# A change to a kernel

A Trainium2 kernel in Tile. Each change is traced through the code before it is run; then its result is given, and at the end why.

## The inputs

From the reference program:

~~~python
kernel_name = 'mk_conv_seq_d2_conv_nhwc128_c3e75e'
~~~

The reference program's inputs, by name, type and shape:

~~~text
x: float32 [8, 128, 128, 128]
L0_conv_w_qkv: float32 [128, 384]
L0_conv_w_out: float32 [128, 128]
L0_conv_b_out: float32 [128]
L0_conv_gamma: float32 [128]
L0_conv_beta: float32 [128]
L1_conv_Win: float32 [128, 512]
L1_conv_conv_w: float32 [256, 1, 3, 3]
L1_conv_conv_b: float32 [256]
L1_conv_Wxproj: float32 [256, 10]
L1_conv_dt_weight: float32 [4, 256, 8]
L1_conv_A_log: float32 [1024, 1]
L1_conv_D_param: float32 [1024]
L1_conv_dt_bias: float32 [1024]
L1_conv_gamma: float32 [256]
L1_conv_beta: float32 [256]
L1_conv_Wout: float32 [256, 128]
~~~

## The kernel

This version passes the check below.

~~~python
from contextlib import ExitStack, contextmanager
import concourse.bass as bass
import concourse.tile as tile
from concourse import mybir
from concourse.masks import make_identity
from concourse._compat import with_exitstack
F32 = mybir.dt.float32
BF16 = mybir.dt.bfloat16
AF = mybir.ActivationFunctionType
ALU = mybir.AluOpType
AX = mybir.AxisListType
PSUM = bass.MemoryType.PSUM
DRAM = bass.MemoryType.DRAM
P = 128
B = 8
H = W = 128
L = H * W
NH, HD = 4, 32
NC2 = 2
R = 8
K = 4
GW = 4
GN = GW * H
NG = W // GW
BK = 4
LATER = 1
CH = 1024
CW = CH // H
NCH = L // CH
EPS0 = 1e-3
EPS1 = 1e-5
NAT, TURN = 0, 1
def split3(nc, parts, x):
    for j in range(3):
        nc.vector.tensor_copy(parts[j], x)
        if j < 2:
            nc.vector.tensor_tensor(x, x, parts[j], ALU.subtract)
def pipeline(n, stages):
    for t in range(n + max(lag for lag, _ in stages)):
        for lag, stage in stages:
            if 0 <= t - lag < n:
                stage(t - lag)
def deepest_first(*stages):
    return [(i, s) for i, s in reversed(list(enumerate(stages)))]
@contextmanager
def in_order(tc):
    bb = tc.nc.cur_bb
    first = len(bb.bb.instructions)
    yield
    assert tc.nc.cur_bb is bb
    info = mybir.DependencyInfo(mybir.DependencyClass.NoSync, mybir.DependencyReason.DATA)
    last = {}
    for i in bb.bb.instructions[first:]:
        if i.engine in last:
            tc.add_manual_dep(i, last[i.engine].name, info, reason="in_order")
        last[i.engine] = i
@with_exitstack
def layer0(ctx: ExitStack, tc, xT, w_qkv, w_out, b_out, gamma, beta, win, x1, zs):
    nc = tc.nc
    const = ctx.enter_context(tc.tile_pool(name="l0c", bufs=1))
    wp = ctx.enter_context(tc.tile_pool(name="l0w", bufs=2))
    sm = ctx.enter_context(tc.tile_pool(name="l0s", bufs=4))
    ps = ctx.enter_context(tc.tile_pool(name="l0p", bufs=6, space=PSUM))
    psc = ctx.enter_context(tc.tile_pool(name="l0pc", bufs=1, space=PSUM))
    ident = const.tile([P, P], F32, name="ident")
    make_identity(nc, ident)
    ones = const.tile([P, P], F32, name="ones")
    nc.vector.memset(ones, 1.0)
    half = const.tile([P, GW], F32, name="half")
    nc.vector.memset(half, -0.5)
    wq = const.tile([P, 3 * P], F32, name="wq")
    nc.sync.dma_start(wq, w_qkv)
    wz = const.tile([P, NC2 * P], F32, name="wz")
    nc.sync.dma_start(wz, win[:, NC2 * P :])
    wo = const.tile([P, P], F32, name="wo")
    nc.sync.dma_start(wo, w_out)
    bb = const.tile([P, GW, P], F32, name="bb")
    for i in range(GW):
        nc.sync.dma_start(bb[:, i, :], b_out.to_broadcast([P, P]))
    gb = const.tile([P, 2], F32, name="gb")
    nc.sync.dma_start(gb[:, 0:1], gamma)
    nc.sync.dma_start(gb[:, 1:2], beta)
    mean = const.tile([P, 2], F32, name="mean")
    nc.vector.tensor_reduce(mean[:, 0:1], wo, AX.X, ALU.add)
    nc.vector.tensor_reduce(mean[:, 1:2], bb[:, 0, :], AX.X, ALU.add)
    nc.vector.tensor_scalar(mean, mean, 1.0 / P, None, ALU.mult)
    nc.vector.tensor_scalar(wo, wo, mean[:, 0:1], None, ALU.subtract)
    nc.vector.tensor_scalar(bb, bb, mean[:, 1:2], None, ALU.subtract)
    xs = [const.tile([P, W, H], F32, name=f"x{i}") for i in range(2)]
    vts, ctxs = [], []
    for i in range(3):
        vt = const.tile([P, GW, P + 1], F32, name=f"vt{i}")
        nc.vector.memset(vt[:, :, P : P + 1], 1.0)
        vts.append(vt)
    for i in range(2):
        cn = const.tile([P, P], F32, name=f"ctxn{i}")
        nc.vector.memset(cn, 0.0)
        ctxs.append(cn)
    total = const.tile([P, P + 1], F32, name="total")
    pc = psc.tile([P, P + 1], F32, name="pc")
    pm = psc.tile([P, 2, P], F32, name="pmx")
    def group(b, g):
        return xs[b % 2][:, g * GW : (g + 1) * GW, :]
    def load(b, pieces=range(8)):
        for i in pieces:
            s = slice(16 * i, 16 * i + 16)
            nc.sync.dma_start(xs[b % 2][:, s, :], xT[b, :, s, :])
    def gate(b):
        turned = b % K >= 2
        more = b + 2 < B
        for g in range(NG):
            v = group(b, g)
            if turned:
                v = wp.tile([P, GW, P], F32, name="v", tag="o", bufs=3)
                nc.vector.tensor_copy(
                    v, xs[b % 2].rearrange("p w h -> p h w")[:, g * GW : (g + 1) * GW, :]
                )
            for c in range(NC2):
                pz = ps.tile([P, GW, P], F32, name="pz", tag="ps")
                nc.tensor.matmul(pz, wz[:, c * P : c * P + P], v, start=True, stop=True)
                z = wp.tile([P, GW, P], F32, name="z", tag="k", bufs=7)
                nc.scalar.activation(z, pz, AF.Silu)
                nc.sync.dma_start(zs[b, c][:, g * GN : g * GN + GN], z.rearrange("p w h -> p (w h)"))
            if more and not turned and g % 4 == 3:
                load(b + 2, [g // 4])
        if more and turned:
            load(b + 2)
    def context(b):
        ks, pks, ms, runs, scales = {}, {}, {}, {}, {}
        def key(g):
            pk = ps.tile([P, GW, P], F32, name="pk", tag="ps")
            nc.tensor.matmul(pk, wq[:, P : 2 * P], group(b, g), start=True, stop=True)
            ks[g] = k = wp.tile([P, GW, P], F32, name="k", tag="k", bufs=7)
            nc.scalar.copy(k, pk)
            pks[g] = pk
        def larger(g):
            pk = pks.pop(g)
            j, i = divmod(g, BK)
            if i == 1:
                runs[j] = run = wp.tile([P, GW, P], F32, name="run")
                nc.vector.tensor_tensor(run, pk, ks[g - 1], ALU.max)
            elif i > 1:
                nc.vector.tensor_tensor(runs[j], pk, runs[j], ALU.max)
            if i == BK - 1:
                run = runs[j]
                nc.vector.tensor_tensor(run[:, 0:2], run[:, 0:2], run[:, 2:4], ALU.max)
                nc.vector.tensor_tensor(run[:, 0], run[:, 0], run[:, 1], ALU.max)
        def fold(g):
            j, i = divmod(g, BK)
            if i < BK - 1:
                return
            run = runs.pop(j)
            turned = ps.tile([P, P], F32, name="pmt", tag="ps")
            nc.tensor.transpose(turned, run[:, 0, :], ident)
            ms[j] = m = sm.tile([P, 1], F32, name="m")
            nc.vector.tensor_reduce(m, turned, AX.X, ALU.max)
            if j:
                nc.vector.tensor_tensor(m, m, ms[j - 1], ALU.max)
                scales[j] = a = sm.tile([P, 1], F32, name="a")
                nc.vector.tensor_tensor(a, ms.pop(j - 1), m, ALU.subtract)
            runs[j] = dg = sm.tile([P, P], F32, name="dg", bufs=2)
            nc.vector.tensor_scalar(dg, ident, m, None, ALU.mult)
        def spread(g):
            j, i = divmod(g, BK)
            if i == BK - 1:
                nc.tensor.matmul(pm[:, j % 2, :], ones, runs.pop(j), start=True, stop=True)
                if j:
                    nc.scalar.activation(scales[j], scales[j], AF.Exp)
        def value(g):
            pv = ps.tile([P, GW, P], F32, name="pv", tag="ps")
            nc.tensor.matmul(pv, wq[:, 2 * P : 3 * P], group(b, g), start=True, stop=True)
            nc.scalar.copy(vts[g % 3][:, :, 0:P], pv)
        def subtract(g):
            mb = pm[:, g // BK % 2 : g // BK % 2 + 1, :]
            nc.vector.tensor_tensor(ks[g], ks[g], mb.to_broadcast([P, GW, P]), ALU.subtract)
        def raise_to(g):
            nc.scalar.activation(ks[g], ks[g], AF.Exp)
        def add(g):
            k = ks.pop(g)
            j, n = divmod(g, BK)
            for i in range(GW):
                nc.tensor.matmul(
                    pc, k[:, i, :], vts[g % 3][:, i, :],
                    start=(n == 0 and i == 0), stop=(n == BK - 1 and i == GW - 1),
                )
            if n < BK - 1:
                return
            if j:
                nc.vector.scalar_tensor_tensor(total, total, scales.pop(j), pc, ALU.mult, ALU.add)
            else:
                nc.vector.tensor_copy(total, pc)
            if g == NG - 1:
                rs = sm.tile([P, 1], F32, name="rs")
                nc.vector.reciprocal(rs, total[:, P : P + 1])
                for h in range(NH):
                    s = slice(HD * h, HD * h + HD)
                    nc.vector.tensor_scalar(
                        ctxs[b % 2][s, s], total[s, s], rs[s, :], HD**-0.5, ALU.mult, ALU.mult
                    )
        return key, larger, fold, spread, value, subtract, raise_to, add
    def attend(b):
        cn = ctxs[b % 2]
        qs, gs, os, vs, ys = {}, {}, {}, {}, {}
        def query(g):
            pq = ps.tile([P, GW * NH, HD], F32, name="pq", tag="ps")
            nc.tensor.matmul(pq, wq[:, 0:P], group(b, g), start=True, stop=True)
            qm = sm.tile([P, GW * NH, 1], F32, name="qm")
            nc.vector.tensor_reduce(qm, pq, AX.X, ALU.max)
            qs[g] = q = wp.tile([P, GW * NH, HD], F32, name="q", bufs=3)
            nc.vector.tensor_tensor(q, pq, qm.to_broadcast([P, GW * NH, HD]), ALU.subtract)
        def exponent(g):
            nc.scalar.activation(qs[g], qs[g], AF.Exp)
        def normalize(g):
            q = qs[g]
            t = sm.tile([P, GW * NH, 1], F32, name="qs")
            nc.vector.tensor_reduce(t, q, AX.X, ALU.add)
            nc.vector.reciprocal(t, t)
            nc.gpsimd.tensor_tensor(q, q, t.to_broadcast([P, GW * NH, HD]), ALU.mult)
        def through_wo(g):
            q = qs.pop(g).rearrange("p (w n) d -> p w (n d)", w=GW)
            pg = ps.tile([P, GW, P], F32, name="pg", tag="ps")
            for i in range(GW):
                nc.tensor.matmul(pg[:, i, :], q[:, i, :], wo, start=True, stop=True)
            gs[g] = gt = wp.tile([P, GW, P], F32, name="gt")
            nc.scalar.copy(gt, pg)
        def through_context(g):
            po = ps.tile([P, GW, P], F32, name="po", tag="ps")
            nc.tensor.matmul(po, cn, gs.pop(g), start=True, stop=True)
            os[g] = o = wp.tile([P, GW, P], F32, name="o", bufs=3)
            nc.vector.tensor_tensor(o, po, bb, ALU.add)
            vs[g] = sq = wp.tile([P, GW, P], F32, name="sq")
            nc.scalar.activation(sq, o, AF.Square)
        def variance(g):
            var = sm.tile([P, GW], F32, name="var")
            nc.vector.tensor_reduce(var, vs[g], AX.X, ALU.add)
            vs[g] = var
        def scale(g):
            var = vs[g]
            nc.gpsimd.tensor_scalar(var, var, 1.0 / P, EPS0, ALU.mult, ALU.add)
            rstd = sm.tile([P, GW, 1], F32, name="rstd")
            nc.gpsimd.tensor_tensor(rstd[:, :, 0], var, half, ALU.pow)
            vs[g] = d = wp.tile([P, GW, P], F32, name="d")
            i3 = ident.rearrange("p (o c) -> p o c", o=1)
            nc.gpsimd.tensor_tensor(
                d, i3.to_broadcast([P, GW, P]), rstd.to_broadcast([P, GW, P]), ALU.mult
            )
        def turn(g):
            o, d = os.pop(g), vs.pop(g)
            ys[g] = pt = ps.tile([P, GW, P], F32, name="pt", tag="ps")
            for i in range(GW):
                nc.tensor.matmul(pt[:, i, :], o[:, i, :], d[:, i, :], start=True, stop=True)
        def finish(g):
            y = wp.tile([P, GW, P], F32, name="x1t")
            nc.scalar.activation(y, ys.pop(g), AF.Identity, bias=gb[:, 1:2], scale=gb[:, 0:1])
            xg = group(b, g)
            nc.gpsimd.tensor_tensor(xg, y, xg, ALU.add)
            if g % 2 == 1:
                t = xs[b % 2][:, (g - 1) * GW : (g + 1) * GW, :].rearrange("p w h -> p (w h)")
                nc.sync.dma_start(x1[b][:, (g - 1) * GN : (g + 1) * GN], t)
        return query, exponent, normalize, through_wo, through_context, variance, scale, turn, finish
    def image(b):
        key = larger = fold = spread = value = subtract = raise_to = add = None
        query = exponent = normalize = through_wo = through_context = None
        variance = scale = turn = finish = None
        later = LATER if b >= 0 else 0
        if b + 1 < B:
            key, larger, fold, spread, value, subtract, raise_to, add = context(b + 1)
        if b >= 0:
            (query, exponent, normalize, through_wo, through_context, variance, scale, turn,
             finish) = attend(b)
        def at(stage, g):
            if stage is not None and 0 <= g < NG:
                stage(g)
        for t in range(later + NG + BK + 2):
            a = t - later
            at(scale, t - 2)
            at(finish, t - 3)
            at(query, t)
            at(through_wo, t - 1)
            at(exponent, t)
            at(subtract, a - BK - 1)
            at(raise_to, a - BK - 1)
            at(key, a)
            at(normalize, t)
            at(fold, a - 1)
            at(value, a - BK - 1)
            at(larger, a)
            at(through_context, t - 1)
            at(add, a - BK - 2)
            at(turn, t - 2)
            at(spread, a - 1)
            at(variance, t - 1)
            if t == 0 and b > 0:
                gate(b - 1)
    with in_order(tc):
        load(0)
        load(1)
        for b in range(-1, B):
            image(b)
        gate(B - 1)
@with_exitstack
def layer1_front(ctx: ExitStack, tc, x1, win, conv_w, conv_b, wxp, d_par, ubs, xds, xps, gts, gs):
    nc = tc.nc
    const = ctx.enter_context(tc.tile_pool(name="l1c", bufs=1))
    big = ctx.enter_context(tc.tile_pool(name="l1b", bufs=1))
    wp = ctx.enter_context(tc.tile_pool(name="l1w", bufs=3))
    pa = ctx.enter_context(tc.tile_pool(name="l1pa", bufs=2, space=PSUM))
    pj = ctx.enter_context(tc.tile_pool(name="l1pj", bufs=1, space=PSUM))
    pm = ctx.enter_context(tc.tile_pool(name="l1pm", bufs=2, space=PSUM))
    ON_PE = ((1, -1), (1, 1))
    ON_ACT = ((-1, -1), (-1, 0), (-1, 1))
    ON_DVE = ((0, -1), (0, 0), (0, 1), (1, 0))
    def tap(dw, dh):
        return 3 * (dh + 1) + dw + 1
    ident = const.tile([P, P], F32, name="ident1")
    make_identity(nc, ident)
    one3 = const.tile([3, P], BF16, name="one3")
    nc.vector.memset(one3, 1.0)
    cw = const.tile([P, NC2, 9], F32, name="cw")
    nc.sync.dma_start(cw, conv_w.rearrange("(c p) t -> p c t", p=P))
    cb = const.tile([P, NC2], F32, name="cb")
    nc.sync.dma_start(cb, conv_b.rearrange("(c p) o -> p (c o)", p=P))
    wx = const.tile([P, NC2, 32], F32, name="wx")
    nc.vector.memset(wx, 0.0)
    nc.sync.dma_start(wx[:, :, 0 : R + 2], wxp.rearrange("(c p) r -> p c r", p=P))
    bsel = const.tile([P, 2, P], F32, name="bsel")
    for hf in range(2):
        nc.vector.tensor_copy(bsel[:, hf, :], ident[:, 32 * hf + R : 32 * hf + R + 1].to_broadcast([P, P]))
    sd = const.tile([P, K, NC2], F32, name="sd")
    nc.sync.dma_start(sd, d_par.rearrange("(k c p) o -> p k (c o)", p=P, c=NC2))
    wi = const.tile([P, NC2, P], F32, name="wi")
    nc.sync.dma_start(wi, win[:, 0 : NC2 * P].rearrange("p (c m) -> p c m", c=NC2))
    wt = const.tile([P, len(ON_PE), NC2, P], F32, name="wt")
    ones = wp.tile([P, P], F32, name="ones1", tag="tb", bufs=4)
    nc.vector.memset(ones, 1.0)
    for j, d in enumerate(ON_PE):
        for c in range(NC2):
            dg = wp.tile([P, P], F32, name="dg1", tag="tb", bufs=4)
            nc.vector.tensor_scalar(dg, ident, cw[:, c, tap(*d) : tap(*d) + 1], None, ALU.mult)
            p = pm.tile([P, P], F32, name="pw", tag="m")
            nc.tensor.matmul(p, ones, dg, start=True, stop=True)
            nc.vector.tensor_tensor(wt[:, j, c, :], wi[:, c, :], p, ALU.mult)
    xins, xbs, xdt = [], [], []
    for i in range(2):
        xi = const.tile([P, CW + 1, H + 2], F32, name=f"xi{i}")
        nc.gpsimd.memset(xi, 0.0)
        xins.append(xi)
        xb = const.tile([P, NC2, CW + 2, H + 2], F32, name=f"xb{i}")
        nc.gpsimd.memset(xb, 0.0)
        xbs.append(xb)
        xd = const.tile([P, 512], F32, name=f"xd{i}")
        nc.gpsimd.memset(xd, 0.0)
        xdt.append(xd)
    ures = big.tile([P, NC2, L], F32, name="ures")
    uturn = ures.rearrange("p c (w h) -> p c h w", h=H)
    inner = slice(1, H + 1)
    N = B * NCH
    SEQ = (4, 6, 5, 7, 0, 1, 2, 3)
    def place_of(n):
        return SEQ[n // NCH % B], n % NCH
    accs, sums, pxs, prs, pbs, gls, dus = {}, {}, {}, {}, {}, {}, {}
    def load(n):
        b, g = place_of(n)
        x = xins[n % 2]
        cols = CW + 1 if g < NCH - 1 else CW
        src = x1[b].rearrange("c (w h) -> c w h", h=H)[:, g * CW : g * CW + cols, :]
        nc.sync.dma_start(x[:, 0:cols, inner], src)
        if g == NCH - 1:
            nc.gpsimd.memset(x[:, CW, :], 0.0)
    def project(n, c):
        pxs[n, c] = px = pj.tile([P, CW, H], F32, name="pxb", tag="pj")
        for hf in range(2):
            nc.tensor.matmul(
                px[:, hf * 4 : hf * 4 + 4, :], wi[:, c, :], xins[n % 2][:, hf * 4 : hf * 4 + 4, inner],
                start=True, stop=True,
            )
    def place(n, c):
        g = n % NCH
        xb, old = xbs[n % 2], xbs[(n - 1) % 2]
        nc.scalar.copy(xb[:, c, 1 : CW + 1, inner], pxs.pop((n, c)))
        if g == 0:
            nc.gpsimd.memset(xb[:, c, 0, :], 0.0)
        else:
            nc.scalar.copy(old[:, c, CW + 1, inner], xb[:, c, 1, inner])
            nc.scalar.copy(xb[:, c, 0, inner], old[:, c, CW, inner])
        if g == NCH - 1:
            nc.gpsimd.memset(xb[:, c, CW + 1, :], 0.0)
    def at(n, c, dw, dh):
        return xbs[n % 2][:, c, 1 + dw : 1 + dw + CW, 1 + dh : 1 + dh + H]
    def taps_pe(n, c):
        accs[n, c] = acc = pa.tile([P, CW, H], F32, name="acc", tag="acc")
        for hf in range(2):
            s = slice(hf * 4, hf * 4 + 4)
            for j, (dw, dh) in enumerate(ON_PE):
                x = xins[n % 2][:, hf * 4 + dw : hf * 4 + dw + 4, 1 + dh : 1 + dh + H]
                nc.tensor.matmul(acc[:, s, :], wt[:, j, c, :], x, start=(j == 0), stop=(j == len(ON_PE) - 1))
    def taps_act(n, c):
        for j, d in enumerate(ON_ACT):
            if j:
                t = wp.tile([P, CW, H], F32, name="tap", tag="tb", bufs=4)
            else:
                t = wp.tile([P, CW, H], F32, name="tap", tag="ta", bufs=2)
            nc.scalar.activation(t, at(n, c, *d), AF.Copy, scale=cw[:, c, tap(*d) : tap(*d) + 1])
            if j:
                nc.gpsimd.tensor_tensor(sums[n, c], sums[n, c], t, ALU.add)
            else:
                sums[n, c] = t
    def taps_dve(n, c):
        acc = accs[n, c]
        nc.vector.tensor_tensor(acc, sums.pop((n, c)), acc, ALU.add)
        for d in ON_DVE:
            nc.vector.scalar_tensor_tensor(
                acc, at(n, c, *d), cw[:, c, tap(*d) : tap(*d) + 1], acc, ALU.mult, ALU.add
            )
    def silu(n, c):
        g = n % NCH
        u = ures[:, c, g * CH : g * CH + CH]
        nc.scalar.activation(u, accs.pop((n, c)).rearrange("p w h -> p (w h)"), AF.Silu, bias=cb[:, c : c + 1])
    def rows(n):
        g = n % NCH
        prs[n] = p = pm.tile([2 * 32, 512], F32, name="pr", tag="m")
        for c in range(NC2):
            for hf in range(2):
                u = ures[:, c, g * CH + hf * 512 : g * CH + hf * 512 + 512]
                nc.tensor.matmul(p[32 * hf : 32 * hf + 32, :], wx[:, c, :], u, start=(c == 0), stop=(c == NC2 - 1))
    def keep_rows(n):
        b, g = place_of(n)
        t = xdt[n % 2]
        nc.scalar.copy(t[0:64, :], prs.pop(n))
        for hf in range(2):
            s = slice(g * CH + hf * 512, g * CH + hf * 512 + 512)
            nc.sync.dma_start(xds[b][:, s], t[32 * hf : 32 * hf + R + 2, :])
    def spread(n, hf):
        pbs[n, hf] = p = pm.tile([P, 1, 512], F32, name="pb", tag="m")
        nc.tensor.matmul(p[:, 0, :], bsel[:, hf, :], xdt[n % 2], start=True, stop=True)
    def by_b(n):
        b, g = place_of(n)
        dst = ubs[b, NAT].rearrange("c p l -> p c l")
        for hf in range(2):
            s = slice(g * CH + hf * 512, g * CH + hf * 512 + 512)
            u = ures[:, :, s]
            nc.vector.tensor_tensor(u, u, pbs.pop((n, hf)).to_broadcast([P, NC2, 512]), ALU.mult)
            nc.sync.dma_start(dst[:, :, s], u)
    def sums_at(n, c):
        b, g = place_of(n)
        i = NCH - 1 - g if b // 2 % 2 == 1 else g
        if b >= 4:
            return gts[b % 2, c, :, i].rearrange("p e q -> p (e q)")
        return gs[b % 2, c][:, i * CH : i * CH + CH]
    def load_sum(n, c):
        b, g = place_of(n)
        if b // 2 != 2:
            gls[n, c] = gl = wp.tile([P, CH], F32, name="gl", tag="d", bufs=2)
            if b // 2 == 0:
                nc.sync.dma_start(gl.rearrange("p (e q) -> p e q", e=NCH), gts[b % 2, c, :, :, g])
            else:
                nc.sync.dma_start(gl, sums_at(n, c))
    def sum_d(n):
        b, g = place_of(n)
        s = b // 2
        for c in range(NC2):
            t = wp.tile([P, CH], F32, name="du", tag="tb", bufs=4)
            u, dst = ures[:, c, g * CH : g * CH + CH], t
            if s >= 2:
                u = u.rearrange("p (w i h) -> p w i h", w=CW, h=8)
                dst = t.rearrange("p (i w h) -> p w i h", w=CW, h=8)
            nc.scalar.activation(dst, u, AF.Copy, scale=sd[:, s, c : c + 1])
            if s == 0:
                gl = gls.pop((n, c)).rearrange("p (e h) -> p h e", h=8)
                tw = t.rearrange("p (w h) -> p w h", w=CW)
                nc.gpsimd.tensor_tensor(tw, tw, gl, ALU.add)
            elif s != 2:
                gl = gls.pop((n, c))
                nc.gpsimd.tensor_tensor(gl, gl, t[:, ::-1] if s % 2 == 1 else t, ALU.add)
                t = gl
            dus[n, c] = t
    def store_sum(n, c):
        nc.sync.dma_start(sums_at(n, c), dus.pop((n, c)))
    half = (R + 2) // 2
    xws = {}
    def load_rows(b, i):
        r = slice(i * half, i * half + half)
        xws[b, i] = x = wp.tile([P, half, H], F32, name="xw", tag="tc", bufs=2)
        nc.sync.dma_start(x, xds[b].rearrange("r (w h) -> w r h", h=H)[:, r, :])
    def split(b, i):
        r = slice(i * half, i * half + half)
        x = xws.pop((b, i))
        pt = pj.tile([P, half, P], F32, name="ptx", tag="pj")
        for j in range(half):
            nc.tensor.transpose(pt[:, j, :], x[:, j, :], ident)
        y = wp.tile([P, half, W], F32, name="xh", tag="tc", bufs=2)
        nc.scalar.copy(y, pt)
        for order, v in ((TURN, y), (NAT, x)):
            q = wp.tile([P, 3, half, P], BF16, name="parts", tag="tb", bufs=4)
            split3(nc, [q[:, j] for j in range(3)], v)
            dst = xps[b, order].rearrange("j r (a e) -> a j r e", e=P)
            for j in range(3):
                nc.sync.dma_start(dst[:, j, r, :], q[:, j])
    def turn(dst):
        for c in range(NC2):
            for i in range(NCH):
                k = NCH * c + i
                t = wp.tile([P, CW, W], F32, name="turned", tag="tc" if k % 3 == 2 else "tb", bufs=2 if k % 3 == 2 else 4)
                copy = nc.scalar.copy if k % 5 in (1, 3) else nc.vector.tensor_copy
                copy(t, uturn[:, c, i * CW : i * CW + CW, :])
                nc.sync.dma_start(dst[c][:, i * CH : i * CH + CH], t.rearrange("p h w -> p (h w)"))
    def step(n):
        live, then, later, before = 0 <= n < N, 0 <= n + 1 < N, 0 <= n + 2 < N, 1 <= n <= N
        b, g = place_of(n)
        if live:
            taps_dve(n, 0)
        if before:
            keep_rows(n - 1)
        if then:
            project(n + 1, 1)
            place(n + 1, 1)
        if live:
            taps_pe(n, 1)
        if later:
            load(n + 2)
        if before:
            for c in range(NC2):
                store_sum(n - 1, c)
        if live:
            for c in range(NC2):
                load_sum(n, c)
        if before:
            for hf in range(2):
                spread(n - 1, hf)
        if before and g == 0:
            by_b(n - 1)
            turn(ubs[place_of(n - 1)[0], TURN])
        if then:
            taps_act(n + 1, 0)
        if live:
            silu(n, 0)
        if then:
            taps_pe(n + 1, 0)
        if later:
            project(n + 2, 0)
        if live:
            taps_dve(n, 1)
        if then:
            taps_act(n + 1, 1)
        if before and g != 0:
            by_b(n - 1)
        if live:
            silu(n, 1)
        if later:
            place(n + 2, 0)
        if live:
            rows(n)
            sum_d(n)
        if n >= NCH and g in (1, 2):
            split(place_of(n - NCH)[0], g - 1)
        if n >= NCH and g in (0, 1):
            load_rows(place_of(n - NCH)[0], g)
    with in_order(tc):
        for n in range(-2, N + 1):
            step(n)
        for i in range(2):
            if i == 1:
                load_rows(SEQ[-1], 1)
            split(SEQ[-1], i)
@with_exitstack
def layer1_scan(ctx: ExitStack, tc, ubs, xps, zs, gs, dtw, dtb, a_log, gamma, beta, w_out, out):
    nc = tc.nc
    const = ctx.enter_context(tc.tile_pool(name="l2c", bufs=1))
    big = ctx.enter_context(tc.tile_pool(name="l2b", bufs=1))
    wp = ctx.enter_context(tc.tile_pool(name="l2w", bufs=3))
    sm = ctx.enter_context(tc.tile_pool(name="l2s", bufs=4))
    px = ctx.enter_context(tc.tile_pool(name="l2px", bufs=3, space=PSUM))
    pe = ctx.enter_context(tc.tile_pool(name="l2pe", bufs=1, space=PSUM))
    dram = ctx.enter_context(tc.tile_pool(name="l2d", bufs=1, space=DRAM))
    tc.strict_bb_all_engine_barrier()
    sa = const.tile([P, K, NC2], F32, name="sa")
    nc.sync.dma_start(sa, a_log.rearrange("(k c p) o -> p k (c o)", p=P, c=NC2))
    nc.scalar.activation(sa, sa, AF.Exp)
    nc.vector.tensor_scalar(sa, sa, -1.0, None, ALU.mult)
    D2 = 2 * P
    wparts = dram.tile([3, R, K, D2], BF16, name="wparts")
    bparts = dram.tile([3, K, D2], BF16, name="bparts")
    for dst, src, rows in ((wparts, dtw.rearrange("k r d -> r k d"), R), (bparts, dtb.rearrange("o (k d) -> o k d", d=D2), 1)):
        x = wp.tile([rows, K, D2], F32, name="w32", tag="sp", bufs=3)
        nc.sync.dma_start(x, src)
        q = wp.tile([rows, 3, K, D2], BF16, name="w16", tag="ub", bufs=4)
        split3(nc, [q[:, j] for j in range(3)], x)
        for j in range(3):
            if rows == 1:
                nc.sync.dma_start(dst[j : j + 1], q[:, j])
            else:
                nc.sync.dma_start(dst[j], q[:, j])
    NR = R + 2
    half = const.tile([P, GW, 2], F32, name="half2")
    nc.vector.memset(half, -0.5)
    rws, dws = [], []
    for i in range(3):
        t = const.tile([P, CH], BF16, name=f"rows{i}")
        nc.gpsimd.memset(t, 0.0)
        nc.gpsimd.memset(t[64:96, :], 1.0)
        rws.append(t)
    for i in range(2):
        t = const.tile([P, D2], BF16, name=f"dtw{i}")
        nc.gpsimd.memset(t, 0.0)
        dws.append(t)
    csel = const.tile([P, P], BF16, name="csel")
    nc.gpsimd.memset(csel, 0.0)
    nc.gpsimd.memset(csel[96:99, :], 1.0)
    wg = const.tile([P, NC2, P], F32, name="wg")
    nc.sync.dma_start(wg, w_out.rearrange("(c p) m -> p c m", p=P))
    gb = const.tile([P, 2, NC2], F32, name="gb2")
    nc.sync.dma_start(gb[:, 0, :], gamma.rearrange("(c p) o -> p (c o)", p=P))
    nc.sync.dma_start(gb[:, 1, :], beta.rearrange("(c p) o -> p (c o)", p=P))
    means = wp.tile([P, P], F32, name="means", tag="r", bufs=2)
    nc.vector.memset(means, 1.0 / (NC2 * P))
    mean = const.tile([P, 32], F32, name="mean2")
    nc.vector.memset(mean, 0.0)
    nc.vector.memset(mean[:, 0:1], 1.0 / (NC2 * P))
    sel = const.tile([P, NC2, 2], F32, name="sel")
    nc.vector.memset(sel, 0.0)
    for j in range(2):
        for hf in range(2):
            at = 32 * (2 * j + hf)
            nc.vector.memset(sel[at : at + 1, hf, j : j + 1], 1.0)
    pb = pe.tile([P, P], F32, name="pbw", tag="pt")
    for c in range(NC2):
        bt = wp.tile([P, P], F32, name="bt", tag="z", bufs=5)
        nc.vector.tensor_copy(bt, gb[:, 1, c : c + 1].to_broadcast([P, P]))
        nc.tensor.matmul(pb, bt, wg[:, c, :], start=(c == 0), stop=(c == NC2 - 1))
    bw = const.tile([P, P], F32, name="bw")
    nc.vector.tensor_copy(bw, pb)
    for c in range(NC2):
        nc.vector.tensor_scalar(wg[:, c, :], wg[:, c, :], gb[:, 0, c : c + 1], None, ALU.mult)
    pb = pe.tile([P, P], F32, name="pbm", tag="pt")
    for c in range(NC2):
        nc.tensor.matmul(pb, means, wg[:, c, :], start=(c == 0), stop=(c == NC2 - 1))
    for c in range(NC2):
        nc.vector.tensor_tensor(wg[:, c, :], wg[:, c, :], pb, ALU.subtract)
    y = big.tile([P, NC2, L], F32, name="y")
    yturn = y.rearrange("p c (w h) -> p c h w", h=H)
    class Slot:
        def __init__(self, n, o, s):
            self.o, self.s = o, s
            self.b, self.k = o // 4 + 2 * s, o % 4
            self.back = self.k % 2 == 1
            self.order = NAT if self.k >= 2 else TURN
            self.dt_image, dt_dir = 2 * self.k + self.b // 4, self.b % 4
            self.dt_order = NAT if dt_dir >= 2 else TURN
            self.dt_turned_back = self.back != (dt_dir % 2 == 1)
            self.y_turned = (self.order == TURN) != (s >= 2)
            self.y_back = s % 2 == 1
            self.dw = dws[n % 2]
        def weights(self):
            w = self.dw
            for i in range(3):
                for j in range(3):
                    at = NR * (3 * j + i)
                    nc.sync.dma_start(w[at : at + R, :], wparts[j, :, self.k, :])
            nc.sync.dma_start(w[9 * NR : 9 * NR + 3, :], bparts[:, self.s, :])
        def at(self, i):
            return NCH - 1 - i if self.back else i
        def y_at(self, i, hf):
            m = 2 * self.at(i) + hf
            if self.y_back:
                m = 2 * NCH - 1 - m
            if self.y_turned:
                v = yturn[:, :, m * GW : m * GW + GW, :]
            else:
                v = y[:, :, m * GN : m * GN + GN].rearrange("p c (a b) -> p c a b", b=H)
            return v[:, :, ::-1, ::-1] if self.y_back else v
    units = []
    for o in range(B):
        for s in ([3, 0, 1, 2] if o % 4 < 2 else [1, 2, 3, 0]):
            sl = Slot(len(units) // NCH, o, s)
            units += [(sl, i) for i in range(NCH)]
    ubt, sp, da, st = {}, {}, {}, {}
    def fill_y(o, m):
        nc.sync.dma_start(y[:, :, m * CH : m * CH + CH], gs[o // 4].rearrange("c p l -> p c l")[:, :, m * CH : m * CH + CH])
    def load_rows(n):
        sl, i = units[n]
        m = sl.at(i)
        if i == 0:
            sl.weights()
        rw = rws[n % 3]
        md = NCH - 1 - m if sl.dt_turned_back else m
        src = xps[sl.dt_image, sl.dt_order].rearrange("j r l -> (j r) l")
        for j in range(3):
            nc.sync.dma_start(rw[3 * NR * j : 3 * NR * j + 3 * NR, :], src[:, md * CH : md * CH + CH])
        nc.sync.dma_start(rw[96:99, :], xps[sl.b, sl.order, :, R + 1, m * CH : m * CH + CH])
    def load(n):
        sl, i = units[n]
        m = sl.at(i)
        ubt[n] = wp.tile([P, NC2, CH], F32, name="ubt", tag="ub", bufs=4)
        nc.sync.dma_start(ubt[n], ubs[sl.b, sl.order].rearrange("c p l -> p c l")[:, :, m * CH : m * CH + CH])
    def delta(n, c):
        sl, i = units[n]
        rw = rws[n % 3]
        da[n, c] = p = px.tile([P, CH], F32, name="px")
        for hf in range(2):
            if sl.dt_turned_back:
                src = rw[:, (1 - hf) * 512 : (1 - hf) * 512 + 512][:, ::-1]
            else:
                src = rw[:, hf * 512 : hf * 512 + 512]
            nc.tensor.matmul(p[:, hf * 512 : hf * 512 + 512], sl.dw[:, c * P : c * P + P], src, start=True, stop=True)
    def soften(n, c):
        sp[n, c] = t = wp.tile([P, CH], F32, name="sp", tag="sp", bufs=3)
        nc.scalar.activation(t, da[n, c], AF.Softplus)
    def decay(n, c):
        sl, i = units[n]
        nc.scalar.activation(da[n, c], sp[n, c], AF.Exp, scale=sa[:, sl.s, c : c + 1])
    def weigh(n, c):
        nc.gpsimd.tensor_tensor(ubt[n][:, c, :], ubt[n][:, c, :], sp.pop((n, c)), ALU.mult)
    def scan(n, c):
        sl, i = units[n]
        x, e = da[n, c], ubt[n][:, c, :]
        start = 0.0 if i == 0 else st[n - 1][:, c : c + 1]
        if sl.back:
            nc.vector.tensor_tensor_scan(e[:, ::-1], x[:, ::-1], e[:, ::-1], start, ALU.mult, ALU.add)
        else:
            nc.vector.tensor_tensor_scan(e, x, e, start, ALU.mult, ALU.add)
    def state(n):
        sl, i = units[n]
        st.pop(n - 1, None)
        if i < NCH - 1:
            st[n] = t = sm.tile([P, NC2], F32, name="state")
            at = 0 if sl.back else CH - 1
            nc.vector.tensor_reduce(t, ubt[n][:, :, at : at + 1], AX.X, ALU.max)
    cps, ts = {}, {}
    def spread(n, hf, tag):
        cps[n, hf] = p = pe.tile([P, 1, GN], F32, name="pc", tag=tag)
        nc.tensor.matmul(p[:, 0, :], csel, rws[n % 3][:, hf * 512 : hf * 512 + 512], start=True, stop=True)
    def emit(n, hf):
        sl, i = units[n]
        h = ubt[n][:, :, hf * 512 : hf * 512 + 512]
        c = cps.pop((n, hf)).to_broadcast([P, NC2, GN])
        if hf == 0:
            da.pop((n, 0))
            p = da.pop((n, 1))
        if hf == 1:
            nc.vector.tensor_tensor(h, h, c, ALU.mult)
        elif sl.y_turned:
            ts[n] = p.rearrange("p (c b a) -> p c b a", c=NC2, a=GW)
            t = p.rearrange("p (c b a) -> p c a b", c=NC2, a=GW)
            split = "p c (a b) -> p c a b"
            nc.vector.tensor_tensor(t, h.rearrange(split, b=H), c.rearrange(split, b=H), ALU.mult)
        else:
            t = p.rearrange("p (c q) -> p c q", c=NC2)
            ts[n] = t.rearrange("p c (a b) -> p c a b", b=H)
            nc.vector.tensor_tensor(t, h, c, ALU.mult)
    def gather(n):
        sl, i = units[n]
        v = sl.y_at(i, 0)
        if sl.y_turned:
            v = v.rearrange("p c a b -> p c b a")
        nc.vector.tensor_tensor(v, v, ts.pop(n), ALU.add)
    def add(n):
        sl, i = units[n]
        h = ubt.pop(n)[:, :, 512:].rearrange("p c (a b) -> p c a b", b=H)
        v = sl.y_at(i, 1)
        for c in range(NC2):
            nc.gpsimd.tensor_tensor(v[:, c], v[:, c], h[:, c], ALU.add)
    zt, rst, pts = {}, {}, {}
    def piece(m, hf):
        return y[:, :, (2 * m + hf) * GN : (2 * m + hf + 1) * GN]
    def mirrored(o, m, hf):
        p = 2 * m + hf
        return 2 * NCH - 1 - p if o % 2 == 1 else p
    def fetch(o, m, hf):
        zt[m, hf] = z = wp.tile([P, NC2, GN], F32, name="z", bufs=5)
        p = mirrored(o, m, hf)
        nc.sync.dma_start(z, zs[o].rearrange("c p l -> p c l")[:, :, p * GN : p * GN + GN])
    def gate(o, m, hf):
        z, ym = zt[m, hf], piece(m, hf)
        nc.vector.tensor_tensor(z, ym[:, :, ::-1] if o % 2 == 1 else ym, z, ALU.mult)
        nc.scalar.activation(ym, z, AF.Square)
    def moments(o, m):
        pm = pe.tile([P, GN], F32, name="pm", tag="pt")
        for c in range(NC2):
            for j in range(2):
                for hf in range(2):
                    at = 32 * (2 * j + hf)
                    v = piece(m, hf) if j else zt[m, hf]
                    nc.tensor.matmul(pm[at : at + 32, :], mean, v[:, c, :], start=(c == 0), stop=(c == NC2 - 1))
        if o + 1 < B:
            fill_y(o + 1, m)
        sr = wp.tile([P, GN], F32, name="sr", bufs=1)
        nc.scalar.copy(sr, pm)
        pts[m] = p = pe.tile([P, GW, NC2, 2], F32, name="pq", tag="pt")
        for w in range(GW):
            nc.tensor.matmul(p[:, w], sr[:, w * H : w * H + H], sel, start=True, stop=True)
    def deviation(o, m):
        mv = sm.tile([P, GW, NC2, 2], F32, name="mv")
        nc.vector.tensor_copy(mv, pts.pop(m))
        rst[m] = rstd = sm.tile([P, GW, NC2], F32, name="rstd")
        nc.vector.tensor_tensor(rstd, mv[:, :, :, 0], mv[:, :, :, 0], ALU.mult)
        nc.vector.tensor_tensor(rstd, mv[:, :, :, 1], rstd, ALU.subtract)
        nc.vector.tensor_scalar(rstd, rstd, 0.0, EPS1, ALU.max, ALU.add)
        nc.gpsimd.tensor_tensor(rstd, rstd, half, ALU.pow)
    def project(o, m, hf):
        z = zt.pop((m, hf))
        pts[m, hf] = po = pe.tile([P, GW, P], F32, name="po", tag="pt")
        for w in range(GW):
            for c in range(NC2):
                nc.tensor.matmul(po[:, w, :], z[:, c, w * H : w * H + H], wg[:, c, :], start=(c == 0), stop=(c == NC2 - 1))
    def store(o, m, hf):
        po, rstd = pts.pop((m, hf)), rst[m]
        r = wp.tile([P, GW, P], F32, name="r", bufs=2)
        for w in range(GW):
            nc.vector.scalar_tensor_tensor(r[:, w, :], po[:, w, :], rstd[:, w, hf : hf + 1], bw, ALU.mult, ALU.add)
        s = slice(mirrored(o, m, hf) * GW, mirrored(o, m, hf) * GW + GW)
        dst = out[o].rearrange("a e c -> e a c") if o % 4 >= 2 else out[o]
        nc.sync.dma_start(dst[:, s, :], r)
    after = {}
    for o in range(B):
        last = 2 * (o * K + K - 1) * NCH
        for j in range(NCH):
            m = NCH - 1 - j if o % 2 == 1 else j
            t = last + 6 + 13 * j // 4
            for lag, stage, args in (
                (-4, fetch, (0,)), (-4, fetch, (1,)), (-2, gate, (0,)), (-1, gate, (1,)), (0, moments, ()),
                (1, deviation, ()), (1, project, (0,)), (2, store, (0,)), (2, project, (1,)), (3, store, (1,)),
            ):
                after.setdefault(t + lag, []).append((stage, (o, m) + args))
    busy = {t + i for t, todo in after.items() for s, _ in todo if s not in (fetch, gate) for i in range(3)}
    def tail(t):
        for stage, args in after.pop(t, []):
            stage(*args)
    for m in range(NCH):
        fill_y(0, NCH - 1 - m)
    N = len(units)
    def step(n):
        live = 0 <= n < N
        then = n + 1 < N
        before = 1 <= n <= N
        if before:
            emit(n - 1, 0)
            if 2 * n in busy:
                spread(n - 1, 1, "pc")
            emit(n - 1, 1)
            gather(n - 1)
        if n + 2 < N:
            load_rows(n + 2)
        if live:
            for c in range(NC2):
                decay(n, c)
            for c in range(NC2):
                weigh(n, c)
        if then:
            delta(n + 1, 0)
        tail(2 * n)
        if live:
            for c in range(NC2):
                scan(n, c)
            state(n)
        if then:
            soften(n + 1, 0)
            delta(n + 1, 1)
            soften(n + 1, 1)
        if live:
            spread(n, 0, "pc")
            if 2 * n + 2 not in busy:
                spread(n, 1, "pt")
        tail(2 * n + 1)
        if before:
            add(n - 1)
        if n + 3 < N:
            load(n + 3)
    with in_order(tc):
        for n in range(2):
            load_rows(n)
        for n in range(3):
            load(n)
        for c in range(NC2):
            delta(0, c)
            soften(0, c)
        for n in range(N + 20):
            step(n)
    assert not after and not ubt and not zt
@with_exitstack
def tile_kernel(ctx: ExitStack, tc, a, out):
    dram = ctx.enter_context(tc.tile_pool(name="dram", bufs=1, space=DRAM))
    x1 = dram.tile([B, P, L], F32, name="x1")
    ubs = dram.tile([B, 2, NC2, P, L], F32, name="ubs")
    xds = dram.tile([B, R + 2, L], F32, name="xds")
    xps = dram.tile([B, 2, 3, R + 2, L], BF16, name="xps")
    zs = dram.tile([B, NC2, P, L], F32, name="zs")
    gts = dram.tile([2, NC2, P, NCH, NCH, CW * CW], F32, name="gts")
    gs = dram.tile([2, NC2, P, L], F32, name="gs")
    layer0(
        tc, a["x"], a["L0_conv_w_qkv"], a["L0_conv_w_out"], a["L0_conv_b_out"],
        a["L0_conv_gamma"], a["L0_conv_beta"], a["L1_conv_Win"], x1, zs,
    )
    layer1_front(
        tc, x1, a["L1_conv_Win"], a["L1_conv_conv_w"], a["L1_conv_conv_b"], a["L1_conv_Wxproj"],
        a["L1_conv_D_param"], ubs, xds, xps, gts, gs,
    )
    layer1_scan(
        tc, ubs, xps, zs, gs, a["L1_conv_dt_weight"], a["L1_conv_dt_bias"], a["L1_conv_A_log"],
        a["L1_conv_gamma"], a["L1_conv_beta"], a["L1_conv_Wout"], out,
    )
_ROWS = ("L0_conv_b_out", "L1_conv_dt_bias")
_COLUMNS = (
    "L0_conv_gamma", "L0_conv_beta", "L1_conv_conv_b", "L1_conv_A_log", "L1_conv_D_param",
    "L1_conv_gamma", "L1_conv_beta",
)
def _laid_out(name, v):
    if name == "x":
        return v.transpose(0, 3, 2, 1)
    if name == "L1_conv_dt_weight":
        return v.transpose(0, 2, 1)
    if name == "L1_conv_conv_w":
        return v.reshape(v.shape[0], 9)
    if name in _ROWS:
        return v.reshape(1, -1)
    if name in _COLUMNS:
        return v.reshape(-1, 1)
    return v
def kernel(**inputs):
    import numpy as np
    import concourse.bacc as bacc
    from concourse.bass_utils import run_bass_kernel_spmd
    nc = bacc.Bacc("TRN2", target_bir_lowering=False, num_devices=1)
    arrays, args = {}, {}
    for name, v in inputs.items():
        v = np.ascontiguousarray(_laid_out(name, np.asarray(v)))
        arrays[f"in_{name}"] = v
        args[name] = nc.dram_tensor(f"in_{name}", v.shape, mybir.dt.from_np(v.dtype), kind="ExternalInput").ap()
    out = nc.dram_tensor("out_0", (B, H, W, P), F32, kind="ExternalOutput").ap()
    with tile.TileContext(nc) as tc:
        tile_kernel(tc, args, out)
    r = run_bass_kernel_spmd(nc, [arrays], core_ids=[0])
    return r.results[0]["out_0"]
~~~

## The check

Each version is built for the chip and then run in the instruction-level simulator with its race detector on. The run must end, and the outputs must be finite and agree with the reference within bounds. A version can fail by a data race, a semaphore race, a deadlock, NaN or inf, wrong values, a read of memory that it has not written, or a refusal by the build. The simulator fills memory that was never written with NaN and refuses most reads of bytes that still belong to an earlier tile. Tile gives a tile its slot at its first write; tiles of one tag take their slots in the order in which the code first writes them, while other ready work may be reordered; a deadlock over slots is found when the kernel is built.

## Change 1, to the kernel above

~~~diff
--- before.py
+++ after.py
@@ -649,6 +649,7 @@
             self.dt_turned_back = self.back != (dt_dir % 2 == 1)
             self.y_turned = (self.order == TURN) != (s >= 2)
             self.y_back = s % 2 == 1
+            self.place = n % K
             self.dw = dws[n % 2]
         def weights(self):
             w = self.dw
@@ -674,8 +675,9 @@
             sl = Slot(len(units) // NCH, o, s)
             units += [(sl, i) for i in range(NCH)]
     ubt, sp, da, st = {}, {}, {}, {}
-    def fill_y(o, m):
-        nc.sync.dma_start(y[:, :, m * CH : m * CH + CH], gs[o // 4].rearrange("c p l -> p c l")[:, :, m * CH : m * CH + CH])
+    def add_d(o, m):
+        v = y[:, :, m * CH : m * CH + CH]
+        nc.gpsimd.dma_start(v, gs[o // 4].rearrange("c p l -> p c l")[:, :, m * CH : m * CH + CH], accum_op=ALU.add)
     def load_rows(n):
         sl, i = units[n]
         m = sl.at(i)
@@ -733,12 +735,18 @@
         sl, i = units[n]
         h = ubt[n][:, :, hf * 512 : hf * 512 + 512]
         c = cps.pop((n, hf)).to_broadcast([P, NC2, GN])
-        if hf == 0:
-            da.pop((n, 0))
-            p = da.pop((n, 1))
+        if sl.place == 0:
+            v = sl.y_at(i, hf)
+            split = "p c (a b) -> p c a b"
+            nc.vector.tensor_tensor(v, h.rearrange(split, b=H), c.rearrange(split, b=H), ALU.mult)
+            if hf == 1:
+                ubt.pop(n)
+            return
         if hf == 1:
             nc.vector.tensor_tensor(h, h, c, ALU.mult)
-        elif sl.y_turned:
+            return
+        p = da.pop((n, 1))
+        if sl.y_turned:
             ts[n] = p.rearrange("p (c b a) -> p c b a", c=NC2, a=GW)
             t = p.rearrange("p (c b a) -> p c a b", c=NC2, a=GW)
             split = "p c (a b) -> p c a b"
@@ -765,15 +773,17 @@
     def mirrored(o, m, hf):
         p = 2 * m + hf
         return 2 * NCH - 1 - p if o % 2 == 1 else p
-    def fetch(o, m, hf):
-        zt[m, hf] = z = wp.tile([P, NC2, GN], F32, name="z", bufs=5)
-        p = mirrored(o, m, hf)
-        nc.sync.dma_start(z, zs[o].rearrange("c p l -> p c l")[:, :, p * GN : p * GN + GN])
-    def gate(o, m, hf):
+    def fetch(o, m):
+        for hf in range(2):
+            zt[m, hf] = z = wp.tile([P, NC2, GN], F32, name="z", bufs=5)
+            p = mirrored(o, m, hf)
+            nc.sync.dma_start(z, zs[o].rearrange("c p l -> p c l")[:, :, p * GN : p * GN + GN])
+    def gate(o, m, hf, eng):
         z, ym = zt[m, hf], piece(m, hf)
-        nc.vector.tensor_tensor(z, ym[:, :, ::-1] if o % 2 == 1 else ym, z, ALU.mult)
-        nc.scalar.activation(ym, z, AF.Square)
-    def moments(o, m):
+        eng.tensor_tensor(z, ym[:, :, ::-1] if o % 2 == 1 else ym, z, ALU.mult)
+    def square(m, hf):
+        nc.scalar.activation(piece(m, hf), zt[m, hf], AF.Square)
+    def moments(m):
         pm = pe.tile([P, GN], F32, name="pm", tag="pt")
         for c in range(NC2):
             for j in range(2):
@@ -781,24 +791,28 @@
                     at = 32 * (2 * j + hf)
                     v = piece(m, hf) if j else zt[m, hf]
                     nc.tensor.matmul(pm[at : at + 32, :], mean, v[:, c, :], start=(c == 0), stop=(c == NC2 - 1))
-        if o + 1 < B:
-            fill_y(o + 1, m)
-        sr = wp.tile([P, GN], F32, name="sr", bufs=1)
+        pts[m, "rows"] = pm
+    def keep(m):
+        pm = pts[m, "rows"]
+        pts[m, "rows"] = sr = wp.tile([P, GN], F32, name="sr", bufs=1)
         nc.scalar.copy(sr, pm)
+    def to_tokens(m):
+        sr = pts.pop((m, "rows"))
         pts[m] = p = pe.tile([P, GW, NC2, 2], F32, name="pq", tag="pt")
         for w in range(GW):
             nc.tensor.matmul(p[:, w], sr[:, w * H : w * H + H], sel, start=True, stop=True)
-    def deviation(o, m):
+    def variance(m):
         mv = sm.tile([P, GW, NC2, 2], F32, name="mv")
         nc.vector.tensor_copy(mv, pts.pop(m))
         rst[m] = rstd = sm.tile([P, GW, NC2], F32, name="rstd")
         nc.vector.tensor_tensor(rstd, mv[:, :, :, 0], mv[:, :, :, 0], ALU.mult)
         nc.vector.tensor_tensor(rstd, mv[:, :, :, 1], rstd, ALU.subtract)
         nc.vector.tensor_scalar(rstd, rstd, 0.0, EPS1, ALU.max, ALU.add)
-        nc.gpsimd.tensor_tensor(rstd, rstd, half, ALU.pow)
-    def project(o, m, hf):
+    def deviation(m):
+        nc.gpsimd.tensor_tensor(rst[m], rst[m], half, ALU.pow)
+    def project(m, hf, bank):
         z = zt.pop((m, hf))
-        pts[m, hf] = po = pe.tile([P, GW, P], F32, name="po", tag="pt")
+        pts[m, hf] = po = bank.rearrange("p (w e) -> p w e", w=GW)
         for w in range(GW):
             for c in range(NC2):
                 nc.tensor.matmul(po[:, w, :], z[:, c, w * H : w * H + H], wg[:, c, :], start=(c == 0), stop=(c == NC2 - 1))
@@ -810,59 +824,76 @@
         s = slice(mirrored(o, m, hf) * GW, mirrored(o, m, hf) * GW + GW)
         dst = out[o].rearrange("a e c -> e a c") if o % 4 >= 2 else out[o]
         nc.sync.dma_start(dst[:, s, :], r)
-    after = {}
+    leaving, summed = {}, {}
     for o in range(B):
-        last = 2 * (o * K + K - 1) * NCH
         for j in range(NCH):
             m = NCH - 1 - j if o % 2 == 1 else j
-            t = last + 6 + 13 * j // 4
-            for lag, stage, args in (
-                (-4, fetch, (0,)), (-4, fetch, (1,)), (-2, gate, (0,)), (-1, gate, (1,)), (0, moments, ()),
-                (1, deviation, ()), (1, project, (0,)), (2, store, (0,)), (2, project, (1,)), (3, store, (1,)),
-            ):
-                after.setdefault(t + lag, []).append((stage, (o, m) + args))
-    busy = {t + i for t, todo in after.items() for s, _ in todo if s not in (fetch, gate) for i in range(3)}
-    def tail(t):
-        for stage, args in after.pop(t, []):
-            stage(*args)
-    for m in range(NCH):
-        fill_y(0, NCH - 1 - m)
+            leaving[(o + 1) * K * NCH + j] = o, m
+            summed[((o + 1) * K - 1) * NCH + j + 3] = o, m
     N = len(units)
     def step(n):
         live = 0 <= n < N
         then = n + 1 < N
         before = 1 <= n <= N
+        now, last, soon, fresh = (leaving.get(n + i) for i in (0, -1, 1, 3))
         if before:
             emit(n - 1, 0)
-            if 2 * n in busy:
-                spread(n - 1, 1, "pc")
+            if units[n - 1][0].place:
+                gather(n - 1)
             emit(n - 1, 1)
-            gather(n - 1)
         if n + 2 < N:
             load_rows(n + 2)
+        if fresh:
+            fetch(*fresh)
+        if now:
+            for hf in range(2):
+                square(now[1], hf)
+            moments(now[1])
+        if last:
+            for hf in range(2):
+                store(*last, hf)
         if live:
             for c in range(NC2):
                 decay(n, c)
             for c in range(NC2):
                 weigh(n, c)
+        if soon:
+            gate(*soon, 0, nc.gpsimd)
         if then:
             delta(n + 1, 0)
-        tail(2 * n)
-        if live:
+        if now:
+            keep(now[1])
+            to_tokens(now[1])
+        if live:
+            scan(n, 0)
+            da.pop((n, 0))
+        if then:
+            delta(n + 1, 1)
+        if live:
+            scan(n, 1)
+            state(n)
+        if now:
+            variance(now[1])
+        if then:
             for c in range(NC2):
-                scan(n, c)
-            state(n)
-        if then:
-            soften(n + 1, 0)
-            delta(n + 1, 1)
-            soften(n + 1, 1)
+                soften(n + 1, c)
+        if soon:
+            gate(*soon, 1, nc.vector)
         if live:
             spread(n, 0, "pc")
-            if 2 * n + 2 not in busy:
-                spread(n, 1, "pt")
-        tail(2 * n + 1)
-        if before:
+            spread(n, 1, "pt")
+        if now:
+            p = da.pop((n, 1)) if live else px.tile([P, CH], F32, name="px")
+            for hf in range(2):
+                project(now[1], hf, p[:, hf * 512 : hf * 512 + 512])
+        elif live and units[n][0].place == 0:
+            da.pop((n, 1))
+        if before and units[n - 1][0].place:
             add(n - 1)
+        if now:
+            deviation(now[1])
+        if n in summed:
+            add_d(*summed[n])
         if n + 3 < N:
             load(n + 3)
     with in_order(tc):
@@ -873,9 +904,9 @@
         for c in range(NC2):
             delta(0, c)
             soften(0, c)
-        for n in range(N + 20):
+        for n in range(N + NCH + 1):
             step(n)
-    assert not after and not ubt and not zt
+    assert not da and not ubt and not zt
 @with_exitstack
 def tile_kernel(ctx: ExitStack, tc, a, out):
     dram = ctx.enter_context(tc.tile_pool(name="dram", bufs=1, space=DRAM))
~~~

### Trace

1. The diff in order.
- `Slot` gets `self.place = n % K`.
- `fill_y` becomes `add_d`: a Pool-queue DMA from `gs` that accumulates into a 1024-column piece of `y`.
- `emit` for place 0 writes `y` directly and pops `ubt`. Other places keep the product in `da[n,1]`.
- `fetch` loads both halves (tag `z`, 5 slots). `gate` takes an engine, and `square` is split off.
- `moments`, `keep`, `to_tokens`, `variance` and `deviation` split the old tail (banks `pt`, tiles `sr`, `mv`, `rstd`).
- `project` writes a half of a `px` tile instead of a `pt` tile.
- `leaving` and `summed` replace `after` and `busy`, and `step` is reordered. The final range is `N + NCH + 1`, and the assert names `da`.

2. Does direct writing in place 0 hit the right bytes? The first slot is s=3 for o%4<2 (order TURN, s>=2) and s=1 otherwise (order NAT, s<2). Both give `y_turned` False and `y_back` True. The piece is m = 15 - at(i). For odd o at(i) = 15-i, so m = i; for even o m = 15-i. The previous image leaves in order j when it is even and 15-j when it is odd, which matches. Piece i is overwritten at step base+1+i, and `moments` has read it at step base+i. The order is right, and Tile tracks these accesses.

3. Is every place-0 piece written before a turned slot adds to it? Unit 15 of place 0 is emitted at step base+16, and the first turned `gather` comes at base+17. Every element of `y` is therefore written before it is read, even for o=0. This closes.

4. `add_d`: place 3 is unturned and not backwards, with m = i or 15-i as in `summed`. Its `gather` and `add` for piece j run at step last+j+1, and `add_d` at last+j+3. The gate on that piece is at last+16+j-1. The accumulating DMA is on gpsimd, where the Trainium skill's DMA page puts per-element accumulate (SWDGE only). Source and destination are both F32. Tile orders it after the earlier writers of the piece. This closes.

5. PSUM space: `px` takes 3 tiles of 4 KiB, which is 6 banks, and `pc` and `pt` take one each, 8 in all. `project` for a half writes 512 F32, one bank. On a live step its tile is `da[n,1]` of a place-0 unit. `scan(n,1)` has read it, and the place-0 `emit` never uses it. For n >= 512 a new `px` tile is taken. Bytes and banks fit.

6. Slots of `px` in a leaving step n. `delta(n+1,0)` needs the slot of `da[n-1,1]`. If n-1 was also a leaving step, that tile holds the projection, which `store(*last, hf)` reads on the Vector engine earlier in step n. `delta(n+1,1)` needs `da[n,0]`, read last by `scan(n,0)`, which is written before it. By itself this is sound, but delta now depends on `store`.

7. Slots of tag `z`: 5 slots, two tiles per `fetch`, each released by `project`. Let L be the first leaving step of an image (64 for o=0). Step L-3 fetches pair L, and step L-2 fetches L+1, making 4 tiles. Step L-1 fetches L+2: its half 0 is the fifth tile, and its half 1 needs `project(L,0)`, one step later in the text. Does that block? The Sync queue stops at this fetch. `load_rows(L+1)` of the same step stands before it and `load(L)` was issued at step L-3, so step L can reach `project`. This one resolves.

8. Step L: the fetch of L+3. Half 0 needs `project(L,1)` and half 1 needs `project(L+1,0)`. Step L+1 on Vector runs `store` for pair L with both `r` slots (`bufs=2`) free; the old `means` tile of that tag is long dead. `scan(L+1,·)`, `delta(L+2,·)` and `project(L+1,·)` then proceed. `load_rows(L+2)` was issued before the fetch. This also resolves.

9. Step L+1 on the Sync queue, in code order: `load_rows(L+3)`, fetch of L+4 half 0, fetch of L+4 half 1, the two output DMAs of `store(L)`, then `load(L+4)`. Half 1 is the tenth `z` tile, so five releases are needed: L (two), L+1 (two) and `project(L+2,0)`. The fifth is issued in step L+2. The output DMAs of pair L are behind it, because `in_order` chains all instructions of one engine and the wait sits on the issuing queue.

10. Can step L+2 reach `project(L+2,0)`? On Vector, `store(L+1,0)` does `r = wp.tile(..., name="r", bufs=2)` and writes it. Both `r` slots hold pair L until its two output DMAs have read them, and those DMAs stand behind the blocked fetch of step 9. So `store(L+1,0)` waits on the Sync queue.

11. Does PE need that store? `scan(L+2,0)` and `scan(L+2,1)` follow it on Vector by `in_order`. `project(L+2,0)` writes the tile that `scan(L+2,1)` reads as `da[L+2,1]`, so it must follow that scan. Independently, `delta(L+3,0)` precedes it on PE. That delta needs a `px` slot, while the three are held by `da[L+1,1]` (unread projection), `da[L+2,0]` and `da[L+2,1]`. Both routes lead back to `store(L+1)`.

12. The cycle is closed. Fetch(L+4, half 1) waits for `project(L+2,0)`, which waits for `scan(L+2,1)`. That scan stands behind `store(L+1,0)` on Vector. `store(L+1,0)` waits for the output DMA of `store(L,0)`, which stands behind fetch(L+4, half 1) on Sync. Could another free slot break it? Tags `z` and `r` have exactly 5 and 2 slots. The `bt` and `means` tiles of setup are already released and add none. Reordering is barred, since `in_order` covers the whole loop.

13. Other places, briefly. Tag `pt` goes spread(n-1,1), `pm`, `pq`, spread(n,1), with each reader written before the next writer. The last `store` runs at step 528 = N+16, which is inside the range. `da` is empty at the end, since place 0 pops in `project` or the `elif`. The Pool `gate` has only SBUF operands.

14. Weighing: data order, banks and indices hold up. The fetch three steps ahead over five `z` slots, placed before the stores on the same queue, gives a circular wait on every schedule. It arises at the third leaving step of the first image (about step 66). The forecast is a deadlock over slots, found at the build.

Verdict before the run: it deadlocks (chance of passing: 4 in 100).

### Result

The version deadlocked.

~~~text
DeadlockException: Deadlock detected!
Tile r_31285 (needed by I-31286, InstTensorScalarPtr from kernel.py::823) is waiting for a slot of tag 'r' (without tag= or offset=, a tile's tag is its name) of pool 'l2w' (bufs=2); all of that tag's slots are held by r_31195, r_31201.
Tile z_31182 (needed by I-31183, InstDMACopy from kernel.py::780) is waiting for a slot of tag 'z' (without tag= or offset=, a tile's tag is its name) of pool 'l2w' (bufs=5); all of that tag's slots are held by z_31062, z_31064, z_31100, z_31102, z_31180.
Tile px_31302 (needed by I-31303, InstMatmult from kernel.py::706) is waiting for a slot of tag 'px' (without tag= or offset=, a tile's tag is its name) of pool 'l2px' (bufs=3); all of that tag's slots are held by px_31131, px_31212, px_31223.
If the tiles on a line above must be live at the same time, raise bufs= for their tag or give some of them another tag.
  line 960, in kernel: with tile.TileContext(nc) as tc:
~~~

## Trying a fix

Steps 9 to 12 found it: `z_31182` is the blocked half of the fetch for L+4, `r_31285` is `store(L+1,0)` and `px_31302` is `delta(L+3,0)`. A repair must let that fetch wait on no project beyond its own step; three-step lead forbids this.

~~~diff
--- before.py
+++ after.py
@@ -836,5 +836,5 @@
         then = n + 1 < N
         before = 1 <= n <= N
-        now, last, soon, fresh = (leaving.get(n + i) for i in (0, -1, 1, 3))
+        now, last, soon, fresh = (leaving.get(n + i) for i in (0, -1, 1, 2))
         if before:
             emit(n - 1, 0)
~~~

Step n now fetches pair n+2, with pairs n and n+1 live: only its second half waits, for `project(n,0)`. The two `r` slots needed first were freed by output DMAs issued in step n-1, ahead of this fetch on Sync. The gate still follows its fetch by a step, and no space is added. The risk left is a fault in the accumulating DMA or the reordered stages that the deadlock hid; it looks modest. Chance of passing: 85 in 100.

The patched version passed the check.

The run confirms that a two-step lead removes the deadlock; the patched version was not run on a chip. It cures the fault, adds no ordering, and gives up one step of prefetch lead. "A repair must let that fetch wait on no project beyond its own step" is false: the waits of steps 7 and 8 reach one step ahead and resolve. By code order, fetching three ahead after the stores would resolve too; that was not run.

## Why change 1 failed

The deciding rule comes from the code: `in_order` keeps each queue in code order, so a load may wait for a later release only if nothing leading to that release stands behind the load.

Before the change the same five `z` and two `r` slots sufficed. The spacing `13 * j // 4` put `project` of pair p-2 half 0 at least one half-step before the fetch of pair p half 1.

On a chip. The build stops while the instructions are being ordered, so no program exists and nothing reaches a chip.

On a chip. The build stops while the instructions are being ordered, so no program exists and nothing reaches a chip.

The trace in hindsight. Steps 9 to 12 decided it and hold. The message shows the three slot waits, on `z`, `r` and `px`; the queue order that joins them comes from the code. Steps 7 and 8 rightly let the two earlier fetches through: their last releases also lie one step later, but need nothing queued behind the fetch. Step 1 is wrong in one detail, which decides nothing: outside place 0 only the product of half 0 goes to `da[n,1]`, and that of half 1 stays in `ubt[n]`. The accumulating DMA, the place-0 overwrite and the shared `px` banks remain in the patched version, which passed the same check.

To carry over. When a prefetch is moved earlier on a queue that keeps code order, count its tiles against `bufs` and find which step releases the slot it needs. If that release is later in the code, check whether it needs anything queued behind the prefetch.
